# A change to a kernel

A Trainium2 kernel in raw Bass. Each change is traced through the code before it is run; then its result is given, and at the end why.

## The inputs

The reference program's inputs, by name, type and shape:

~~~text
L0_attn_a_x: float32 [8, 512, 256]
L0_attn_a_Wq: float32 [256, 256]
L0_attn_a_Wk: float32 [256, 256]
L0_attn_a_Wv: float32 [256, 256]
L0_attn_a_Wo: float32 [256, 256]
L0_attn_a_Wbeta: float32 [16, 256]
L0_attn_a_rms_weight: float32 [256]
L0_attn_b_wq: float32 [256, 256]
L0_attn_b_bq: float32 [256]
L0_attn_b_wk: float32 [256, 256]
L0_attn_b_bk: float32 [256]
L0_attn_b_wv: float32 [256, 256]
L0_attn_b_bv: float32 [256]
L0_attn_b_wo: float32 [256, 256]
L0_attn_b_bo: float32 [256]
L0_ffn_W_exp: float32 [256, 1024]
L0_ffn_b_exp: float32 [1024]
L0_ffn_up_weights: float32 [10, 512, 2, 2]
L0_ffn_up_bias: float32 [1024]
L0_ffn_down_weights: float32 [10, 512, 2, 2]
L0_ffn_W_con: float32 [1024, 256]
L0_ffn_b_con: float32 [256]
L0_ffn_down_bias: float32 [256]
L1_attn_a_log_dt: float32 [256]
L1_attn_a_log_A_real: float32 [256, 32]
L1_attn_a_A_imag: float32 [256, 32]
L1_attn_a_C_real: float32 [256, 32]
L1_attn_a_C_imag: float32 [256, 32]
L1_attn_a_W: float32 [256, 256]
L1_attn_a_b: float32 [256]
L1_attn_b_W_in: float32 [256, 1288]
L1_attn_b_conv_w: float32 [768, 4]
L1_attn_b_conv_b: float32 [768]
L1_attn_b_dt_bias: float32 [8]
L1_attn_b_A_log: float32 [8]
L1_attn_b_norm_w: float32 [512]
L1_attn_b_W_out: float32 [512, 256]
L1_ffn_weight: float32 [256, 256]
L1_ffn_gate_w: float32 [8, 256]
L1_ffn_lora_U: float32 [8, 16, 256]
L1_ffn_lora_V: float32 [8, 256, 16]
~~~

## The kernel

This version passes the check below. Parts that the changes do not touch are left out, as marked.

~~~python
from contextlib import ExitStack
import concourse.bass as bass
from concourse import mybir
ALU = mybir.AluOpType
ACT = mybir.ActivationFunctionType
F32 = mybir.dt.float32
F32R = mybir.dt.float32r
AX = mybir.AxisListType
P = 128
B, S, D = 8, 512, 256
TPB = S // P
NT = B * TPB
KD = D // P
# ... lines 14 to 16 left out
class Core:
    def __init__(self, nc, ctx):
        self.nc, self.ctx, self.sems = nc, ctx, []
        sb = self.sbuf
        self.X = sb("X", [P, NT, D])
        self.bn = sb("bn", [P, NT, 6])
        self.mv = sb("mv", [P, NT, 2])
        self.rstd = sb("rstd", [P, NT])
        self.shift = sb("shift", [P, NT])
# ... lines 26 to 35 left out
    def sbuf(self, name, shape, ctx=None):
        return (ctx or self.ctx).enter_context(self.nc.sbuf_tensor(name, shape, F32))
    def halves(self, name, shape, ctx=None):
        return (ctx or self.ctx).enter_context(self.nc.sbuf_tensor(name, shape, F32R))
    def psum(self, name, shape, ctx=None):
        return (ctx or self.ctx).enter_context(self.nc.psum_tensor(name, shape, F32))
    def sem(self, name, ctx=None):
        handle = self.nc.alloc_semaphore(name)
        self.sems.append(handle)
        return handle
# ... lines 46 to 54 left out
        self.core = core
# ... lines 56 to 59 left out
        core = self.core
# ... lines 61 to 63 left out
        core = self.core
# ... lines 65 to 74 left out
def row_scales(nc, core, tag, aggregated=False, load=None):
# ... lines 76 to 88 left out
class Butterfly:
    def __init__(self, nc, core, sources):
        self.sources = sources
        self.offset = nc.sbuf_base
# ... lines 93 to 96 left out
        self.loaded = core.sem("bf_loaded")
# ... lines 98 to 102 left out
        self.up_d = nc.dram_tensor("bf_up_dram", [P, KD, HID], F32).ap()
        self.down_d = nc.dram_tensor("bf_down_dram", [P, HID // P, D], F32).ap()
# ... lines 105 to 108 left out
    def bring_back(self, sp, n):
        to, src = ((self.up, self.up_d), (self.down, self.down_d))[n]
# ... lines 111 to 124 left out
    def run(self, nc, pool):
# ... lines 126 to 135 left out
        for n in range(2 * NSTAGE):
            up = n < NSTAGE
            rows = [self.up[:, 0, :], self.up[:, 1, :], self.up_b[:, 0, :]] if up else [
# ... lines 139 to 158 left out
def ffn_prepare(nc, core, bf, up_bias, b_con, down_bias):
    with ExitStack() as ctx:
# ... lines 161 to 163 left out
        loaded = core.sem("fp_loaded")
# ... lines 165 to 169 left out
        NH = HID // P
        @block.sync
        def _(sp):
            sp.dma_start(bf.bias_h[:], up_bias).then_inc(ub_in, 16)
# ... lines 174 to 201 left out
class FeedForward:
    NH = HID // P
    RING = 4
    TWICE = 8
    def __init__(self, nc, core, bf, tag, tile, h_lo, psT, psH, psY, back=()):
        self.nc, self.core, self.bf, self.back = nc, core, bf, back
        self.shared = len(psT) == 1
        self.psT, self.psH, self.psY = psT + psY[1:] if self.shared else psT, psH, psY
        NH = self.NH
# ... lines 211 to 213 left out
        self.xn = tile("xn", [P, TPB, D], F32)
# ... lines 215 to 219 left out
        sem = lambda n: core.sem(f"{tag}_{n}")
        self.xn_done, self.xb_done, self.tr_done = sem("xn_done"), sem("xb_done"), sem("tr_done")
# ... lines 222 to 228 left out
    def tensor(self, pe, between):
        nc, psT, psH, psY, NH = self.nc, self.psT, self.psH, self.psY, self.NH
        def turn(b):
            for k in range(KD):
# ... lines 233 to 236 left out
                for j in range(TPB):
                    if k == 0:
                        pe.wait_ge(self.xn_done, TPB * b + j + 1)
# ... lines 240 to 242 left out
        def expand(b, m):
            if NH * b + m >= 2:
                pe.wait_ge(self.h_done, NH * b + m - 1)
            cols = slice(m * P, (m + 1) * P)
# ... lines 247 to 252 left out
        def contract(b, j):
# ... lines 254 to 257 left out
            rows = slice(j * P, (j + 1) * P)
# ... lines 259 to 279 left out
    def scalar(self, act, between):
        nc, core, psT, psH, NH = self.nc, self.core, self.psT, self.psH, self.NH
        def normalize(b, j):
            if b and j == 0:
                act.wait_ge(self.tr_done, KD * b)
            t = TPB * b + j
            nc.scalar.activation(self.xn[:, j, :], core.X[:, t, :], ACT.Identity, bias=core.shift[:, t:t + 1],
                                 scale=core.rstd[:, t:t + 1]).then_inc(self.xn_done, 1)
        def take_turned(b):
            for k in range(KD):
# ... lines 290 to 292 left out
                nc.scalar.activation(self.x_hi[:, k, :], psT[k], ACT.Identity).then_inc(self.x_hi_done, 1)
# ... lines 294 to 296 left out
        for b in range(B):
            for m in range(NH):
# ... lines 299 to 302 left out
                gelu = lambda out: nc.scalar.activation(out, psH[m % 2], ACT.Gelu, bias=self.bf.bias_h[:, m:m + 1])
# ... lines 304 to 307 left out
                gelu(self.h[:, n % self.RING, :]).then_inc(self.h_done, 1)
# ... lines 309 to 313 left out
    def vector(self, dve, between, after_rows=lambda b, j: None):
        nc, core, bf, psT, psY, NH = self.nc, self.core, self.bf, self.psT, self.psY, self.NH
        tt = nc.vector.tensor_tensor
        def split_up(k):
            nc.vector.tensor_copy(self.up_hi[:, k, :], bf.up[:, k, :]).then_inc(self.up_hi_done, 1)
            dve.wait_ge(self.up_hi_done, k + 1)
            tt(self.up_lo[:, k, :], bf.up[:, k, :], self.up_hi[:, k, :], ALU.subtract).then_inc(self.up_done, 1)
        def split_down(n):
            half = slice(n * NH // 2, (n + 1) * NH // 2)
            nc.vector.tensor_copy(self.down[:, half, 0, :], bf.down[:, half, :]).then_inc(self.down_hi_done, 1)
            dve.wait_ge(self.down_hi_done, n + 1)
            tt(self.down[:, half, 1, :], bf.down[:, half, :], self.down[:, half, 0, :],
               ALU.subtract).then_inc(self.down_done, 1)
        def rest_of_turned(b):
            for k in range(KD):
                dve.wait_ge(self.x_hi_done, KD * b + k + 1)
                tt(self.x_lo[:, k, :], psT[k], self.x_hi[:, k, :], ALU.subtract).then_inc(self.x_lo_done, 1)
        def parts_of_hidden(b, m):
# ... lines 332 to 336 left out
            tt(self.h_lo[:, m, :], self.h[:, n % self.RING, :], self.h_hi[:, m, :],
               ALU.subtract).then_inc(self.h_lo_done, 1)
        def add_rows(b, j):
            t = TPB * b + j
            dve.wait_ge(self.xn_done, t + 1)
            tt(core.X[:, t, :], core.X[:, t, :], bf.bias_y[:], ALU.add).then_inc(self.xb_done, 1)
            dve.wait_ge(self.y_ps, t + 1)
            dve.wait_ge(self.xb_done, t + 1)
            tt(core.X[:, t, :], psY[j % 2][:, 0:D], core.X[:, t, :], ALU.add).then_inc(self.x_done, 1)
            dve.wait_ge(self.x_done, t + 1)
            nc.vector.bn_stats(core.bn[:, t, :], core.X[:, t, :]).then_inc(self.bn_done, 1)
        for loaded in self.back[0:1]:
# ... lines 349 to 352 left out
        for loaded in self.back[1:2]:
# ... lines 354 to 401 left out
        self.loaded = core.sem("mx_loaded")
# ... lines 403 to 408 left out
def mixture_stage(nc, core, mx, tag, beside=None, out=None):
    with ExitStack() as ctx:
        ER = E_LORA * R_LORA
        G = E_LORA
        xn = core.sbuf(f"{tag}_xn", [P, TPB, D], ctx)
# ... lines 414 to 422 left out
        sem = lambda n: core.sem(f"{tag}_{n}", ctx)
        xn_done, tr_done, xnT_done, tg_ps, b_ps, max_done, shifted, exp_done = (
            sem("xn_done"), sem("tr_done"), sem("xnT_done"), sem("tg_ps"), sem("b_ps"), sem("max_done"),
# ... lines 426 to 435 left out
        if out is not None:
            @block.sync
            def _(sp):
                to = out.rearrange("b (t p) d -> p (b t) d", p=P)
                for n in range(2 * B):
                    sp.wait_ge(x_done, n + 1)
                    sp.dma_start(to[:, 2 * n:2 * n + 2, :], core.X[:, 2 * n:2 * n + 2, :]).then_inc(stored, 16)
                sp.wait_ge(stored, 16 * 2 * B)
        @block.scalar
        def _(act):
            def normalize(b):
                if b:
                    act.wait_ge(tr_done, KD * b)
                for j in range(TPB):
                    t = TPB * b + j
                    nc.scalar.activation(xn[:, j, :], core.X[:, t, :], ACT.Identity, bias=core.shift[:, t:t + 1],
                                         scale=core.rstd[:, t:t + 1]).then_inc(xn_done, 1)
            def copy_turned(b):
                for k in range(KD):
# ... lines 455 to 457 left out
                    nc.scalar.activation(xnT[:, b % 2, k, :], psT[k][:], ACT.Identity).then_inc(xnT_done, 1)
# ... lines 459 to 461 left out
            for b in range(B):
# ... lines 463 to 471 left out
                nc.scalar.activation(tgT[:], psT[0][:], ACT.Identity).then_inc(tgT_done, 1)
        @block.tensor
        def _(pe):
            def turn(b):
                for k in range(KD):
# ... lines 477 to 480 left out
                    for j in range(TPB):
                        if k == 0:
                            pe.wait_ge(xn_done, TPB * b + j + 1)
# ... lines 484 to 530 left out
        def _(dve):
            def add_rows(b, h):
                t = TPB * b + 2 * h
                dve.wait_ge(y_ps, 2 * b + h + 1)
                dve.wait_ge(xn_done, TPB * (b + 1))
                nc.vector.tensor_tensor(core.X[:, t:t + 2, :], psB[:, b % 2, h], core.X[:, t:t + 2, :],
                                        ALU.add).then_inc(x_done, 1)
            def statistics(b):
                if out is not None:
                    return
                for j in range(TPB):
                    dve.wait_ge(x_done, 2 * b + j // 2 + 1)
                    nc.vector.bn_stats(core.bn[:, TPB * b + j, :], core.X[:, TPB * b + j, :]).then_inc(bn_done, 1)
# ... lines 544 to 547 left out
            for b in range(B):
                dve.wait_ge(tg_ps, b + 1)
                nc.vector.tensor_reduce(gmax[:], pair[:, :, :, ER:], AX.X, ALU.max).then_inc(max_done, 1)
# ... lines 551 to 553 left out
                nc.vector.tensor_tensor(gate[:], pair[:, :, :, ER:], spread(gmax[:], [P, 2, 2, G], 3),
                                        ALU.subtract).then_inc(shifted, 1)
# ... lines 556 to 558 left out
                nc.vector.tensor_reduce(gsum[:], gate4, AX.X, ALU.add).then_inc(sum_done, 1)
# ... lines 560 to 579 left out
CPT = P // NMODE
NMT = D // CPT
NJ = 32
NI = S // NJ
NF = S // P
HB = S // 2
NFT = HB // P
ROUND = 1.5 * 2.0 ** 23
PI = 3.141592653589793
class LongConv:
    def __init__(self, nc, core, ctx, sources):
        self.sources = sources
        self.fwd = core.sbuf("lc_fwd", [P, TPB, S], ctx)
        self.fwd_in, self.loaded = core.sem("lc_fwd_in"), core.sem("lc_loaded")
    def allocate_spectrum(self, core, ctx):
        right = lambda n, s: ctx.enter_context(core.nc.sbuf_tensor(n, s, F32, side="right"))
        self.k = right("lc_k", [P, 2, NFT, 4, D])
# ... lines 597 to 602 stand in the diff
        _, inv, w_t, b = self.sources
        sp.dma_start(self.inv[:], inv.rearrange("(k p) n -> p k n", p=P)).then_inc(self.loaded, 16)
        sp.dma_start(self.w[:], w_t.rearrange("(k p) n -> p k n", p=P)).then_inc(self.loaded, 16)
        sp.dma_start(self.b[:], b.unsqueeze(0).broadcast_to([P, D])).then_inc(self.loaded, 16)
class ConvTaps:
    DT, AR, DR, DI, MAG, SIN, COS, TURN, RN, FR, ABS, T0, T1, NRE, NIM, DEN = range(16)
    LDT, LAR, AIM, CRE, CIM = range(5)
    EXPS, DECAYS, ROOTS, POWERS, TAPS = 2, 5, 11, 14, 22
    RATES, MAGS, PHASES, TURNS, SPREAD, READY = 7, 9, 12, 17, 48, 52
    def __init__(self, nc, core, ctx, lc, sources):
        self.lc, self.sources = lc, sources
        self.par = core.sbuf("ck_par", [P, 5, NMT], ctx)
# ... lines 615 to 626 left out
        self.loaded = core.sem("ck_loaded")
# ... lines 628 to 635 left out
    def tensor(self, nc, pe, b, m):
# ... lines 637 to 642 left out
        for t in range(m * per, (m + 1) * per):
            strip = slice(t % TPB * NJ, (t % TPB + 1) * NJ)
# ... lines 645 to 649 left out
    def move_taps(self, nc, act):
        act.wait_ge(self.k_ps, 1)
        to = self.kT.rearrange("p k (u q c) -> p q u k c", q=TPB, c=CPT)
        taps = self.psK[:].rearrange("p u (r k c) -> p r u k c", r=TPB, c=CPT)
        for q in range(TPB):
            for r in range(TPB):
                nc.scalar.activation(to[r * NJ:(r + 1) * NJ, q], taps[q * NJ:(q + 1) * NJ, r],
                                     ACT.Identity).then_inc(self.kT_done, 1)
    def load(self, sp):
# ... lines 659 to 662 left out
        self.lc.load_forward(sp)
    def spread_taps(self, nc, act, q):
        f = (self.f_re, self.f_im)[q]
        to = self.fm[:, q].rearrange("p t (i c) -> p t i c", c=CPT)
        for c in range(CPT):
            nc.scalar.activation(to[:, :, :, c], f[:], ACT.Identity, scale=self.chan[:, c:c + 1]).then_inc(self.act_n, 1)
    def scalar(self, nc, act, b):
# ... lines 670 to 681 left out
        if b == 2:
            act.wait_ge(self.vec, self.PHASES)
            a(v[:, self.SIN, :], v[:, self.FR, :], ACT.Sin, scale=2 * PI).then_inc(self.act_n, 1)
            a(v[:, self.ABS, :], v[:, self.FR, :], ACT.Abs).then_inc(self.act_n, 1)
            a(f[:, 2, :], f[:, 0, :], ACT.Sin, scale=2 * PI).then_inc(self.act_n, 1)
            a(f[:, 3, :], f[:, 0, :], ACT.Abs).then_inc(self.act_n, 1)
            act.wait_ge(self.act_n, self.ROOTS - 2)
            a(v[:, self.COS, :], v[:, self.ABS, :], ACT.Sin, scale=-2 * PI,
              bias=self.half_pi[:]).then_inc(self.act_n, 1)
            a(f[:, 3, :], f[:, 3, :], ACT.Sin, scale=-2 * PI, bias=self.half_pi[:]).then_inc(self.act_n, 1)
        if b == 3:
# ... lines 693 to 695 left out
            a(g_im[:], g_im[:], ACT.Sin, scale=2 * PI).then_inc(self.act_n, 1)
            a(g_re[:], g_re[:], ACT.Sin, scale=-2 * PI, bias=self.half_pi[:]).then_inc(self.act_n, 1)
# ... lines 698 to 703 left out
    def vector(self, nc, dve, b, j):
# ... lines 705 to 753 left out
        if b == 2 and j > 2:
            step(tt(g_im[:, half(j - 3)], g_im[:, half(j - 3)], g_re[:, half(j - 3)], ALU.subtract))
# ... lines 756 to 780 left out
        if at == (4, 2):
            step(tt(self.f_re[:], f3[0], f3[1], ALU.subtract))
# ... lines 783 to 786 left out
        if at == (5, 0):
            step(stt(self.f_im[:], f3[0], -1.0, f3[1], ALU.mult, ALU.subtract))
# ... lines 789 to 795 left out
def conv_spectra(nc, core, lc, ck, scales_tag):
    with ExitStack() as ctx:
        kT = ck.kT
        psF = core.psum("cs_psF", [P, 2, 512], ctx)
        f_ps = core.sem("cs_f_ps", ctx)
        f_out = core.sem("cs_f_out", ctx)
        scales = RowScales(core, scales_tag, ctx)
        block = ctx.enter_context(nc.Block())
        @block.sync
        def _(sp):
            lc.load(sp)
        @block.tensor
        def _(pe):
            pe.wait_ge(lc.fwd_in, 16)
            pe.wait_ge(ck.kT_done, TPB * TPB)
            for m in range(2 * NF):
                if m >= 2:
                    pe.wait_ge(f_out, m - 1)
                h = m // NF
                taps = range(TPB) if h else range(TPB // 2)
                for k in taps:
                    row = k if h else k + TPB // 2
                    last = nc.tensor.matmul(psF[:, m % 2, 0:D], lc.fwd[:, row, (m % NF) * P:(m % NF + 1) * P],
                                            kT[:, k, :], start=(k == 0), stop=(k == taps[-1]))
                last.then_inc(f_ps, 1)
# ... lines 821 to 826 stand in the diff
            for m in range(2 * NF):
                h, c, ft = m // NF, m % NF // NFT, m % NFT
                k = lc.k[:, h, ft]
                src = psF[:, m % 2, 0:D]
                dve.wait_ge(f_ps, m + 1)
                if c == 0:
                    nc.vector.tensor_copy(k[:, 0, :], src)
                    nc.vector.tensor_copy(k[:, 3, :], src).then_inc(f_out, 1)
# ... lines 835 to 848 stand in the diff
        sem = lambda n: core.sem(f"{tag}_{n}", ctx)
# ... lines 850 to 855 stand in the diff
        @block.scalar
        def _(act):
            def normalize(i):
# ... lines 859 to 869 stand in the diff
                    normalize(i + 1)
# ... lines 871 to 891 stand in the diff
                if i == 0 and u == 0:
                    pe.wait_ge(lc.loaded, 48)
                pe.wait_ge(y_done, 8 * (i + 1))
                pe.wait_ge(g_done, max(4 * i + u - 1, 0))
                for blk in range(2):
                    for n, (c, ft) in enumerate((c, ft) for c in range(2) for ft in range(NFT)):
                        last = nc.tensor.matmul(psY[:, u % 2, blk * HB:(blk + 1) * HB],
                                                y[:, i % 2, blk, ft, c, b * D + dk * P:b * D + (dk + 1) * P],
# ... lines 900 to 911 stand in the diff
                    if i < PAIRS:
                        transform(i, s)
                    if i:
                        inverse(i - 1, s)
                    if i and s == 2:
                        project(i - 1, 0)
                    if i > 1 and s == 0:
                        project(i - 2, 1)
            project(PAIRS - 1, 1)
        @block.gpsimd
        def _(pool):
            def add(out, a, b):
                return nc.gpsimd.tensor_tensor(out, a, b, ALU.add)
            for i in range(PAIRS):
                for s, (ft, blk) in enumerate(steps):
                    halves = lambda q: prod[:, s % 2, q].rearrange("p r c b d -> p r c (b d)")
                    pool.wait_ge(prod_done, 4 * i + s + 1)
                    if i >= 2 and s == 0:
                        pool.wait_ge(c_ps, 4 * (i - 1))
                    if blk == 0:
                        add(y[:, i % 2, 0, ft], halves(0)[:, :, 0], halves(0)[:, :, 1]).then_inc(y_done, 2)
                        add(y[:, i % 2, 1, ft], halves(1)[:, :, 0], halves(1)[:, :, 1]).then_inc(part_done, 1)
                    else:
                        add(part[:], halves(0)[:, :, 0], halves(0)[:, :, 1]).then_inc(part_done, 1)
                        pool.wait_ge(part_done, 2 * (2 * i + ft + 1))
                        add(y[:, i % 2, 1, ft], y[:, i % 2, 1, ft], part[:]).then_inc(y_done, 2)
                for b in range(2):
                    for t in tiles(i, b):
                        if t == 2 * i * TPB:
                            pool.wait_ge(xn_done, 8 * (i + 1))
                            pool.wait_ge(lc.loaded, 48)
                        add(core.X[:, t, :], core.X[:, t, :], lc.b[:]).then_inc(xb_done, 1)
        @block.vector
        def _(dve):
            def products(i, s):
                ft, blk = steps[s]
                dve.wait_ge(f_ps, 4 * i + s + 1)
# ... lines 949 to 952 left out
                for q in range(2 - blk):
                    for r in range(2):
                        last = nc.vector.tensor_tensor(
                            prod[:, s % 2, q, r], psF[:, s % 2].rearrange("p c (b d) -> p c b d", b=2),
                            lc.k[:, q, ft, 2 * r:2 * r + 2, :].unsqueeze(2).broadcast_to([P, 2, 2, D]), ALU.mult)
                last.then_inc(prod_done, 1)
            def update(i, b):
                dve.wait_ge(o_ps, 2 * i + b + 1)
                for j, t in enumerate(tiles(i, b)):
                    dve.wait_ge(xb_done, t + 1)
                    nc.vector.tensor_tensor(core.X[:, t, :], psO[:, j // 2, j % 2, :], core.X[:, t, :],
                                            ALU.add).then_inc(x_done, 1)
                for t in tiles(i, b):
                    dve.wait_ge(x_done, t + 1)
                    nc.vector.bn_stats(core.bn[:, t, :], core.X[:, t, :]).then_inc(bn_done, 1)
# ... lines 968 to 977 stand in the diff
                        update(i - 2, 1)
            update(PAIRS - 1, 1)
def conv_constants():
    import numpy as np
    l = np.arange(-HB, HB)[:, None]
    f = np.arange(HB)[None, :]
    turn = np.pi * (((2 * f + 1) * l) % (2 * S)) / S
    fwd = np.concatenate([np.cos(turn), -np.sin(turn)], 1)
    inv = fwd[HB:].T / HB
    index = np.concatenate([np.arange(NJ), NJ * np.arange(NI).reshape(TPB, NI // TPB).T.reshape(-1)])
    chan = np.arange(P)[:, None] // NMODE == np.arange(CPT)[None, :]
    return [np.ascontiguousarray(a.astype(np.float32)) for a in (fwd, inv, index, chan)]
NH = 16
HD = D // NH
PAD = 32
HPT = P // PAD
NG_H = NH // HPT
# ... lines 995 to 1000 left out
def distance_attention_stage(nc, core, bf, tag, wq, wk, bq, bk, wv, bv, wo, bo, sel):
    with ExitStack() as ctx:
        sbf = lambda n, s: core.sbuf(f"{tag}_{n}", s, ctx)
        sb16 = lambda n, s: ctx.enter_context(nc.sbuf_tensor(f"{tag}_{n}", s, BF16))
        parts_d = nc.dram_tensor(f"{tag}_parts_dram", [B * 2 * KD * 3, P, S], BF16).ap()
        lens_d = nc.dram_tensor(f"{tag}_lens_dram", [B, 3, 2 * NH, S], BF16).ap()
# ... lines 1007 to 1013 left out
        sq = bf.up[:].rearrange("p k (a s) -> p (k a) s", s=S)
        xn = bf.up[:, 0, :].rearrange("p (j d) -> p j d", d=D)
        oT = bf.down[:].rearrange("p (g two) d -> p g (two d)", two=2)
        xnT = sbf("xnT", [P, KD, S])
        raw = sbf("raw", [P, S])
        rest = sbf("rest", [P, S])
        parts = sb16("parts", [P, 2, 3, S])
        lens = sb16("lens", [P, 3, S])
        stack = sb16("stack", [P, 2, 2, HPT, S])
        va = sbf("va", [P, 2, TPB, NH * VW + PAD - VW])
        at_dist = nc.sbuf_base
        dist = sbf("dist", [P, 2, HPT, TPB, S])
        mq = sbf("mq", [P, 2, HPT, TPB])
        at_weights = nc.sbuf_base
        pT = sbf("pT", [P, HPT, 2, 2, S])
# ... lines 1029 to 1033 left out
        psO = core.psum(f"{tag}_psO", [P, 512], ctx)
        free = dist[:, 1].rearrange("p i q s -> p (i q s)")
        sq0 = free[:, 0:2 * KD * S].rearrange("p (k s) -> p k s", s=S)
        xn0 = free[:, 2 * KD * S:2 * KD * S + TPB * D].rearrange("p (j d) -> p j d", d=D)
        word, half = 4, HPT * TPB * S * 4
        at_rows = at_dist + half + (2 * KD * S + TPB * D) * word
        places = {"up_hi": at_weights, "up_lo": at_weights + KD * HID * word, "down": at_weights + 2 * KD * HID * word,
                  "h_hi": at_dist, "h_lo": at_dist + half // 2, "xn": at_rows, "x_hi": at_rows + TPB * D * word,
                  "x_lo": at_rows + (TPB * D + KD * S) * word, "h": at_rows + (TPB * D + 2 * KD * S) * word}
        tile = lambda n, shape, dtype: nc.alloc_sbuf_tensor_at(f"f1_{n}", shape, dtype, offset=places[n])
        ffn = FeedForward(nc, core, bf, "f1", tile, places["h_lo"], [psO[:]], [psT[:, 0, n, :] for n in range(2)],
                          [psT[:, 1, n, :] for n in range(2)])
        sem = lambda n: core.sem(f"{tag}_{n}", ctx)
        loaded, va_set, nbq_done = sem("loaded"), sem("va_set"), sem("nbq_done")
        ring_in, ring_out = sem("ring_in"), sem("ring_out")
        xn_done, sq_done, first_done, rest_done, second_done, split_done = (
            sem("xn_done"), sem("sq_done"), sem("first_done"), sem("rest_done"), sem("second_done"), sem("split_done"))
# ... lines 1051 to 1121 left out
        def _(sp):
# ... lines 1123 to 1133 left out
            def store(b, p):
                sp.wait_ge(split_done, at(b, NPR, p + 1))
                core.behind(sp)
                sp.dma_start(parts_d[bass.ds(at(b, NPR * 3, p * 3), 3)].rearrange("k p s -> p k s"),
                             parts[:, p % 2]).then_inc(parts_out[p % 2], 16)
# ... lines 1139 to 1193 left out
        def _(pe):
# ... lines 1195 to 1198 left out
            def score(b, own, g, i, q):
                to, gg = fill(b, ("s", g, i, q)), g % NG_H
# ... lines 1201 to 1228 left out
            def turn_rows(b, own, k):
                to = fill(b, ("trx", k))
                if k == 0:
                    pe.wait_ge(xn_done, at(own, TPB, TPB))
                for j in range(TPB):
                    rows = (xn0 if b is None else xn)[:, j, k * P:(k + 1) * P]
                    last = turn(to[:, j * P:(j + 1) * P], rows, core.ident[:])
                last.then_inc(ring_in, 1)
            def project(b, p):
                to = fill(b, ("pj", p))
# ... lines 1239 to 1243 left out
            def lengths(b, own):
                to = fill(b, ("len",))
# ... lines 1246 to 1250 left out
            def project_v(b, j):
                to = fill(b, ("v", j))
# ... lines 1253 to 1256 left out
            def out_turn(b, own, j):
                to = fill(b, ("ot", j))
# ... lines 1259 to 1263 left out
            def out_turn_back(b, j):
                to = fill(b, ("tb", j))
# ... lines 1266 to 1269 left out
            def out_project(b, j):
                to = fill(b, ("y", j))
# ... lines 1272 to 1405 left out
        def _(act):
            a = nc.scalar.activation
            def normalise(b):
                core.apart(act)
                for j in range(TPB):
                    t = at(b, TPB, j)
                    a((xn0 if b[0] is None and b[1] == 0 else xn)[:, j, :], core.X[:, t, :], ACT.Identity, bias=core.shift[:, bass.ds(t, 1)],
                      scale=core.rstd[:, bass.ds(t, 1)]).then_inc(xn_done, 1)
# ... lines 1414 to 1506 left out
        def _(dve):
            tt, copy, ts = nc.vector.tensor_tensor, nc.vector.tensor_copy, nc.vector.tensor_scalar
            def scale(first, end, n):
# ... lines 1510 to 1528 left out
            def take_projection(b, own, p):
# ... lines 1530 to 1532 left out
                scale, bias = (-2.0, nbq[:, p:p + 1]) if p < KD else (1.0, bqk[:, 1, p - KD:p - KD + 1])
# ... lines 1534 to 1696 left out
        self.loaded = core.sem("sw_loaded")
# ... lines 1698 to 1706 left out
def state_space_stage(nc, core, tag, sw):
    with ExitStack() as ctx:
# ... lines 1709 to 1711 left out
        xn = sbf("xn", [P, TPB, D])
# ... lines 1713 to 1734 left out
        psY = core.psum(f"{tag}_psY", [P, 512], ctx)
        psO = core.psum(f"{tag}_psO", [P, 512], ctx)
        sem = lambda n: core.sem(f"{tag}_{n}", ctx)
        loaded, cleared, scaled = sw.loaded, sem("cleared"), sem("scaled")
        a_exp = sem("a_exp")
        xn_done, tr_done, xnT_done = sem("xn_done"), sem("tr_done"), sem("xnT_done")
        p_ps, p_done, tap, conv_done, silu_done = sem("p_ps"), sem("p_done"), sem("tap"), sem("conv_done"), sem("silu_done")
        dt_ps, dt_step, dt_act, cs_ps = sem("dt_ps"), sem("dt_step"), sem("dt_act"), sem("cs_ps")
        x_ps, g_ps, c_ps = sem("x_ps"), sem("g_ps"), sem("c_ps")
        xdt_done, xdec_done, g_done, l_done, lexp_done, m_done = (
# ... lines 1745 to 1749 left out
        yT_ps, yT_done, o_ps, x_done = sem("yT_ps"), sem("yT_done"), sem("o_ps"), sem("x_done")
# ... lines 1751 to 1897 left out
        def _(act):
            a = nc.scalar.activation
            def normalise(b):
                if b:
                    act.wait_ge(tr_done, b * KD)
                for j in range(TPB):
                    t = b * TPB + j
                    a(xn[:, j, :], core.X[:, t, :], ACT.Identity, bias=core.shift[:, t:t + 1],
                      scale=core.rstd[:, t:t + 1]).then_inc(xn_done, 1)
# ... lines 1907 to 1945 left out
            def back(b, u, more):
# ... lines 1947 to 1951 left out
                def decays(n):
# ... lines 1953 to 1955 left out
                    for h in range(HM):
                        last = a(lt[:, n % 2, h, :], psC[:, h // 4, (h % 4) * P:(h % 4 + 1) * P], ACT.Relu,
                                 bias=dv[:, CS, n, h:h + 1], scale=-1.0)
# ... lines 1959 to 2147 left out
CT = 16
# ... lines 2149 to 2151 left out
def delta_inputs(nc, core, tag, x, ident, w_qk, w_vb, feat, tok_nbk, beside, cleared):
    with ExitStack() as ctx:
# ... lines 2154 to 2157 left out
        xn = sbf("xn", [P, 4, D])
# ... lines 2159 to 2164 left out
        parts = [sbf(f"part{n}", [P, 2, 4, P // CT, 4, CT]) for n in range(4)]
# ... lines 2166 to 2169 left out
        sem = lambda n: core.sem(f"{tag}_{n}", ctx)
        qk_in, vb_in = sem("qk_in"), sem("vb_in")
        xn_done, tr_done, xnT_done = sem("xn_done"), sem("tr_done"), sem("xnT_done")
# ... lines 2173 to 2196 left out
        def _(sp):
# ... lines 2198 to 2206 left out
            rows = tok_nbk.rearrange("(j p) g i f -> j p i g f", p=P)
# ... lines 2208 to 2488 left out
def delta_scan(nc, core, tag, kx, feat, tok_nbk, wo, rms_w, masks, beside):
    with ExitStack() as ctx:
        sbf = lambda n, s: core.sbuf(f"{tag}_{n}", s, ctx)
        G, Q, H = 4, 32, 2
# ... lines 2493 to 2529 left out
        psO = psDO[0][:, 256:512].rearrange("p (j g t) -> p j g t", j=G, g=G)
        psM = [ps(f"psM{h}", [P, 2, G, G // H, Q])[:, 0] for h in range(H)]
        al = ps("al", [P, 512])
        psY = ps("psY", [P, 512])
        sem = lambda n: core.sem(f"{tag}_{n}", ctx)
        masks_in, loaded, wo_done, eps_set, cleared, zeroed = (
            sem("masks_in"), sem("loaded"), sem("wo_done"), sem("eps_set"), sem("cleared"), sem("zeroed"))
# ... lines 2537 to 2539 left out
        x_ps, q_ps, b_ps, w_ps, o1_ps, e_ps, m_ps, o_ps, y_ps = (
            sem("x_ps"), sem("q_ps"), sem("b_ps"), sem("w_ps"), sem("o1_ps"), sem("e_ps"), sem("m_ps"),
            sem("o_ps"), sem("y_ps"))
# ... lines 2543 to 2558 left out
        def _(sp):
# ... lines 2560 to 2567 left out
            def load_kx(c):
                for h in range(2 * G):
                    rows = slice(h * HD, (h + 1) * HD)
                    sp.dma_start(flat(kx[rows, h]), k_d[c][rows].rearrange("p j n -> p (j n)")).then_inc(kx_in, 16)
# ... lines 2572 to 2586 left out
            def turn(ch, more):
# ... lines 2588 to 2597 left out
                ch.wait(sp, o_ps, 1, 0)
# ... lines 2599 to 2624 left out
        def _(pe):
# ... lines 2626 to 2640 left out
            def within(ch):
# ... lines 2642 to 2646 left out
                last.then_inc(o_ps, 1)
# ... lines 2648 to 2742 left out
        def _(act):
# ... lines 2744 to 2754 left out
            def keys(ch):
# ... lines 2756 to 2758 left out
                a(split(wg[:, :, 1, :]), ng[ch.n // 2 % 2][:, :, ch.u], ACT.Identity).then_inc(wn_done, 1)
                ch.wait(act, q_ps, 1, 0)
                for e in range(2):
                    a(split(nbm[:, :, e, :]), ng[ch.n // 2 % 2][:, :, ch.u], ACT.Identity, scale=par[:, e:e + 1]).then_inc(nbm_done, 1)
            def take_out(ch):
                pos = ch.cc * CT
                ch.wait(act, o_ps, 1, 1)
                a(oTb[:, ch.j % 2, :, pos:pos + CT], psO.rearrange("p j g t -> p (j g) t"),
                  ACT.Identity).then_inc(oe_done, 1)
            def tile_ready(y, u, back):
# ... lines 2769 to 2771 left out
                a(oT[:, u], src, ACT.Identity).then_inc(oT_done, 1)
                a(osq[:, u], src, ACT.Square).then_inc(osq_done, 1)
            def root(y, u):
                y.wait(act, y_ps, 1, 1)
                a(r[:, u:u + 1], (psY, al)[u][:, D:D + 1], ACT.Sqrt, scale=1.0 / D, bias=eps6[:]).then_inc(root_done, 1)
            def turn(ch, more):
                ch.wait(act, wt_done, 1, 1)
                ch.wait(act, w_ps, 1, 0)
                for e in range(2):
                    a(wtm[:, :, e, :], wg[:, :, 0, :], ACT.Identity, scale=par[:, e:e + 1]).then_inc(wtm_done, 1)
# ... lines 2782 to 2784 left out
                a(window(pb, 7, [[8, 6], [48, 13]]), window(bg, 3 * Q + 2, [[1, 6], [Q, 13]]),
                  ACT.Identity).then_inc(pb_done, 1)
                a(window(pb, 14 * 48 + 15, [[16, 8], [128, 7]]), window(bg, 9 * Q + 8, [[1, 8], [Q, 7]]),
                  ACT.Identity).then_inc(pb_done, 1)
# ... lines 2789 to 2821 left out
        def _(dve):
# ... lines 2823 to 2833 left out
            def solve(ch):
# ... lines 2835 to 2837 left out
                for p in range(CT // 2):
                    s, lo = 2 * p, 2 * p + 1
# ... lines 2840 to 2845 left out
                    else:
# ... lines 2847 to 2855 left out
                        red(window(al, at(lo, s), [[AL + 1, nx], [AL, nt]]),
                            window(pb, first - s, [[row + col, nx], [row, nt], [1, s + 1]]), AX.X, ALU.add).then_inc(sol, 1)
                        n += 1
                    if nx == 2:
                        step(n)
                        own_col = window(al, at(lo + 1, lo), [[AL, nt - 1], [1, 1]])
                        stt(own_col, window(bg, CT + s + (lo + 1) * Q, [[Q, nt - 1], [1, 1]]),
                            window(al, at(lo, s), [[1, 1]]), own_col, ALU.mult, ALU.add).then_inc(sol, 1)
# ... lines 2864 to 2883 left out
            def turn(ch, more):
# ... lines 2885 to 2891 left out
                if ch.n:
                    ch.wait(dve, x_ps, 1, 1)
                    tt(residual, vT[:, :, ch.u], psX, ALU.subtract).then_inc(wt_done, 1)
# ... lines 2895 to 2914 left out
                ch.wait(dve, o_ps, 1, 0)
# ... lines 2916 to 2940 left out
def hybrid_layers_program(nc, x, ident, w_qk, w_vb, d_wo, rms_w, par, before, own,
                          w_exp, b_exp, w_con_t, up_w, down_w, up_bias, b_con, down_bias,
                          wq, wk, bq, bk, wv, bv, a_wo, bo, sel,
                          fwd, inv, conv_wt, conv_bias, modes, index, chan,
                          weight_t, gate_t, u_t, v,
                          w_in, conv_w, conv_b, dt_bias, a_log, norm_w, w_out, upto, out):
    with ExitStack() as ctx:
        core = Core(nc, ctx)
        tok_nbk = nc.dram_tensor("tok_nbk", [S, 4, 4, P], F32).ap()
        feat = [nc.dram_tensor(f"feat_{n}", [S // CT // 2, P, 4, P], F32).ap() for n in ("k", "q", "nbk", "v")]
        with ExitStack() as ffn_ctx:
            core.ctx = ffn_ctx
            bf = Butterfly(nc, core, [w_exp, b_exp, w_con_t, up_w, down_w])
            core.ctx = ctx
            with ExitStack() as delta_ctx:
                bf.allocate_folding(core, delta_ctx)
                kx = core.sbuf("ds_kx", [P, 8, 4, 2, 4, CT], delta_ctx)
                delta_inputs(nc, core, "di", x, ident, w_qk, w_vb, feat, tok_nbk, bf, kx)
                delta_scan(nc, core, "ds", kx, feat, tok_nbk, d_wo, rms_w, (par, before, own), bf)
                ffn_prepare(nc, core, bf, up_bias, b_con, down_bias)
            row_scales(nc, core, "r1")
            distance_attention_stage(nc, core, bf, "a1", wq, wk, bq, bk, wv, bv, a_wo, bo,
                                     sel)
            row_scales(nc, core, "r3", True)
            core.clear_semaphores()
            lc = LongConv(nc, core, ffn_ctx, (fwd, inv, conv_wt, conv_bias))
            with ExitStack() as taps_ctx:
                ck = ConvTaps(nc, core, taps_ctx, lc, (modes, index, chan))
# ... lines 2969 to 2975 stand in the diff
        sw = StateSpaceWeights(core, w_in, conv_w, conv_b, dt_bias, a_log, norm_w, w_out, upto)
        mixture_stage(nc, core, mx, "m1", sw)
        row_scales(nc, core, "r6", True)
        state_space_stage(nc, core, "s1", sw)
        row_scales(nc, core, "r7")
        mixture_stage(nc, core, mx, "m2", out=out)
def kernel(**inputs):
    import numpy as np
    import concourse.bacc as _bacc
    from concourse import mybir as _mybir
    from concourse.bass_utils import run_bass_kernel_spmd as _run
# ... lines 2987 to 2991 left out
    par, before, own = delta_constants()
    fwd, inv, index, chan = conv_constants()
    sel = attention_constants()
    laid = dict(
# ... lines 2996 to 3002 left out
        sel=sel, fwd=fwd, inv=inv, conv_wt=c("W").T, conv_bias=c("b"),
# ... lines 3004 to 3023 left out
~~~

## The check

Each version is built for the chip and then run in the instruction-level simulator with its race detector on. The run must end, and the outputs must be finite and agree with the reference within bounds. A version can fail by a data race, a semaphore race, a deadlock, NaN or inf, wrong values, a read of memory that it has not written, or a refusal by the build. The simulator fills memory that was never written with NaN and refuses most reads of bytes that still belong to an earlier tile.

## Change 1, to the kernel above

~~~diff
--- before.py
+++ after.py
@@ -597,6 +597,22 @@
         self.inv = right("lc_inv", [P, NF, HB])
         self.w = right("lc_w", [P, KD, D])
         self.b = right("lc_b", [P, D])
+        parts = lambda n, s: ctx.enter_context(core.nc.sbuf_tensor(n, s, F32R, side="right"))
+        self.fwd_hi, self.fwd_lo = parts("lc_fwd_hi", [P, TPB // 2, S]), parts("lc_fwd_lo", [P, TPB // 2, S])
+        self.w_hi, self.w_lo = parts("lc_w_hi", [P, KD, D]), parts("lc_w_lo", [P, KD, D])
+        self.fwd_hi_done, self.fwd_done = core.sem("lc_fwd_hi_done"), core.sem("lc_fwd_done")
+        self.w_hi_done, self.w_done = core.sem("lc_w_hi_done"), core.sem("lc_w_done")
+    def high_parts(self, nc, act):
+        act.wait_ge(self.fwd_in, 16)
+        nc.scalar.activation(self.fwd_hi[:], self.fwd[:, TPB // 2:, :], ACT.Identity).then_inc(self.fwd_hi_done, 1)
+        act.wait_ge(self.loaded, 48)
+        nc.scalar.activation(self.w_hi[:], self.w[:], ACT.Identity).then_inc(self.w_hi_done, 1)
+    def low_parts(self, nc, dve):
+        dve.wait_ge(self.fwd_hi_done, 1)
+        nc.vector.tensor_tensor(self.fwd_lo[:], self.fwd[:, TPB // 2:, :], self.fwd_hi[:],
+                                ALU.subtract).then_inc(self.fwd_done, 1)
+        dve.wait_ge(self.w_hi_done, 1)
+        nc.vector.tensor_tensor(self.w_lo[:], self.w[:], self.w_hi[:], ALU.subtract).then_inc(self.w_done, 1)
     def load_forward(self, sp):
         sp.dma_start(self.fwd[:], self.sources[0].rearrange("(k p) n -> p k n", p=P)).then_inc(self.fwd_in, 16)
     def load(self, sp):
@@ -821,6 +837,7 @@
         @block.scalar
         def _(act):
             scales.scalar(nc, act)
+            lc.high_parts(nc, act)
         @block.vector
         def _(dve):
             scales.vector(nc, dve, aggregated=True)
@@ -835,14 +852,20 @@
                 else:
                     nc.vector.tensor_scalar(k[:, 1, :], src, -1.0, None, ALU.mult)
                     nc.vector.tensor_copy(k[:, 2, :], src).then_inc(f_out, 1)
-def conv_stage(nc, core, lc, tag):
+                if m == NF:
+                    lc.low_parts(nc, dve)
+def conv_stage(nc, core, lc, bf, tag):
     with ExitStack() as ctx:
         PAIRS = B // 2
-        xn = core.sbuf(f"{tag}_xn", [P, 2, TPB, 2, D], ctx)
+        xn = core.sbuf(f"{tag}_xn", [P, 2, 2, D], ctx)
+        xn_hi = core.halves(f"{tag}_xn_hi", [P, 2, TPB, 2, D], ctx)
+        xn_lo = core.halves(f"{tag}_xn_lo", [P, 2, TPB, 2, D], ctx)
         prod = core.sbuf(f"{tag}_prod", [P, 2, 2, 2, 2, 2, D], ctx)
         part = core.sbuf(f"{tag}_part", [P, 2, 2 * D], ctx)
         y = core.sbuf(f"{tag}_y", [P, 2, 2, NFT, 2, 2 * D], ctx)
-        g = core.sbuf(f"{tag}_g", [P, 2, 2, KD, S], ctx)
+        g = core.sbuf(f"{tag}_g", [P, 2, S], ctx)
+        g_hi = nc.alloc_sbuf_tensor_at(f"{tag}_g_hi", [P, 2, KD, S], F32R, offset=bf.offset)
+        g_lo = nc.alloc_sbuf_tensor_at(f"{tag}_g_lo", [P, 2, KD, S], F32R, offset=bf.offset + 2 * KD * S * 4)
         psF = core.psum(f"{tag}_psF", [P, 2, 2, 512], ctx)
         psY = core.psum(f"{tag}_psY", [P, 2, 512], ctx)
         psO = core.psum(f"{tag}_psO", [P, 2, 2, D], ctx)
@@ -850,6 +873,7 @@
         xn_done, f_ps, prod_done, part_done, y_done, c_ps, g_done, o_ps, xb_done, x_done, bn_done = (
             sem("xn_done"), sem("f_ps"), sem("prod_done"), sem("part_done"), sem("y_done"), sem("c_ps"),
             sem("g_done"), sem("o_ps"), sem("xb_done"), sem("x_done"), sem("bn_done"))
+        xn_lo_done, g_lo_done = sem("xn_lo_done"), sem("g_lo_done")
         block = ctx.enter_context(nc.Block())
         steps = [(ft, blk) for ft in range(NFT) for blk in range(2)]
         tiles = lambda i, b: [(i * 2 + b) * TPB + j for j in range(TPB)]
@@ -859,11 +883,14 @@
                 if i >= 2:
                     act.wait_ge(f_ps, 4 * (i - 1))
                 for k in range(TPB):
+                    if TPB * i + k >= 2:
+                        act.wait_ge(xn_lo_done, TPB * i + k - 1)
                     for b in range(2):
                         t = (i * 2 + b) * TPB + k
-                        nc.scalar.activation(xn[:, i % 2, k, b, :], core.X[:, t, :], ACT.Identity,
-                                             bias=core.shift[:, t:t + 1],
-                                             scale=core.rstd[:, t:t + 1]).then_inc(xn_done, 1)
+                        for to in (xn[:, k % 2, b, :], xn_hi[:, i % 2, k, b, :]):
+                            last = nc.scalar.activation(to, core.X[:, t, :], ACT.Identity, bias=core.shift[:, t:t + 1],
+                                                        scale=core.rstd[:, t:t + 1])
+                        last.then_inc(xn_done, 1)
             normalize(0)
             for i in range(PAIRS):
                 if i + 1 < PAIRS:
@@ -871,21 +898,29 @@
                 for u in range(2 * KD):
                     b, k = u // KD, u % KD
                     act.wait_ge(c_ps, 4 * i + u + 1)
-                    if i >= 2:
-                        act.wait_ge(o_ps, 2 * (i - 2) + b + 1)
-                    nc.scalar.activation(g[:, i % 2, b, k, :], psY[:, u % 2, :], ACT.Gelu).then_inc(g_done, 1)
+                    if 4 * i + u >= 2:
+                        act.wait_ge(g_lo_done, 4 * i + u - 1)
+                    nc.scalar.activation(g[:, u % 2, :], psY[:, u % 2, :], ACT.Gelu)
+                    if i and k == 0:
+                        act.wait_ge(o_ps, 2 * (i - 1) + b + 1)
+                    nc.scalar.activation(g_hi[:, b, k, :], psY[:, u % 2, :], ACT.Gelu).then_inc(g_done, 1)
         @block.tensor
         def _(pe):
             def transform(i, s):
                 ft, blk = steps[s]
                 pe.wait_ge(prod_done, max(4 * i + s - 1, 0))
+                if i == 0 and s == 0:
+                    pe.wait_ge(lc.fwd_done, 1)
                 for c in range(2):
+                    out, m = psF[:, s % 2, c, :], c * NFT + ft
                     for k in range(2):
-                        pe.wait_ge(xn_done, 8 * i + 4 * blk + 2 * (k + 1))
-                        m = c * NFT + ft
-                        last = nc.tensor.matmul(psF[:, s % 2, c, :], lc.fwd[:, TPB // 2 + k, m * P:(m + 1) * P],
-                                                xn[:, i % 2, 2 * blk + k].rearrange("p b d -> p (b d)"),
-                                                start=(k == 0), stop=(k == 1))
+                        pe.wait_ge(xn_lo_done, 4 * i + 2 * blk + k + 1)
+                        hi = xn_hi[:, i % 2, 2 * blk + k].rearrange("p b d -> p (b d)")
+                        lo = xn_lo[:, i % 2, 2 * blk + k].rearrange("p b d -> p (b d)")
+                        cols = slice(m * P, (m + 1) * P)
+                        nc.tensor.matmul(out, lc.fwd_hi[:, k, cols], hi, start=(k == 0), stop=False)
+                        nc.tensor.matmul(out, lc.fwd_hi[:, k, cols], lo, start=False, stop=False)
+                        last = nc.tensor.matmul(out, lc.fwd_lo[:, k, cols], hi, start=False, stop=(k == 1))
                 last.then_inc(f_ps, 1)
             def inverse(i, u):
                 b, dk = u // KD, u % KD
@@ -900,12 +935,17 @@
                                                 lc.inv[:, c * NFT + ft, :], start=(n == 0), stop=(n == 2 * NFT - 1))
                 last.then_inc(c_ps, 1)
             def project(i, b):
-                pe.wait_ge(g_done, 4 * i + KD * (b + 1))
+                pe.wait_ge(g_lo_done, 4 * i + KD * (b + 1))
                 pe.wait_ge(x_done, 4 * (2 * i + b))
+                if i == 0 and b == 0:
+                    pe.wait_ge(lc.w_done, 1)
                 for j in range(TPB):
+                    out, rows = psO[:, j // 2, j % 2, :], slice(j * P, (j + 1) * P)
                     for k in range(KD):
-                        last = nc.tensor.matmul(psO[:, j // 2, j % 2, :], g[:, i % 2, b, k, j * P:(j + 1) * P],
-                                                lc.w[:, k, :], start=(k == 0), stop=(k == KD - 1))
+                        nc.tensor.matmul(out, g_hi[:, b, k, rows], lc.w_hi[:, k, :], start=(k == 0), stop=False)
+                        nc.tensor.matmul(out, g_hi[:, b, k, rows], lc.w_lo[:, k, :], start=False, stop=False)
+                        last = nc.tensor.matmul(out, g_lo[:, b, k, rows], lc.w_hi[:, k, :],
+                                                start=False, stop=(k == KD - 1))
                 last.then_inc(o_ps, 1)
             for i in range(PAIRS + 1):
                 for s in range(4):
@@ -968,10 +1008,26 @@
                 for t in tiles(i, b):
                     dve.wait_ge(bn_done, t + 1)
                     nc.vector.bn_aggr(core.mv[:, t, :], core.bn[:, t, :])
+            def rest_of_rows(i, k):
+                dve.wait_ge(xn_done, 8 * i + 2 * (k + 1))
+                if i >= 2 and k == 0:
+                    dve.wait_ge(f_ps, 4 * (i - 1))
+                nc.vector.tensor_tensor(xn_lo[:, i % 2, k], xn[:, k % 2], xn_hi[:, i % 2, k],
+                                        ALU.subtract).then_inc(xn_lo_done, 1)
+            def rest_of_gelu(i, u):
+                dve.wait_ge(g_done, 4 * i + u + 1)
+                nc.vector.tensor_tensor(g_lo[:, u // KD, u % KD, :], g[:, u % 2, :], g_hi[:, u // KD, u % KD, :],
+                                        ALU.subtract).then_inc(g_lo_done, 1)
+            for k in range(TPB):
+                rest_of_rows(0, k)
             for i in range(PAIRS + 1):
                 for s in range(4):
                     if i < PAIRS:
                         products(i, s)
+                    if i + 1 < PAIRS:
+                        rest_of_rows(i + 1, s)
+                    if i:
+                        rest_of_gelu(i - 1, s)
                     if i and s == 3:
                         update(i - 1, 0)
                     if i > 1 and s == 1:
@@ -2969,7 +3025,7 @@
                 ffn_stage(nc, core, bf, "f2", ck)
                 lc.allocate_spectrum(core, ffn_ctx)
                 conv_spectra(nc, core, lc, ck, "r4")
-            conv_stage(nc, core, lc, "c1")
+            conv_stage(nc, core, lc, bf, "c1")
         core.clear_semaphores()
         mx = MixtureWeights(nc, core)
         row_scales(nc, core, "r5", True, lambda sp: mx.load(sp, weight_t, gate_t, u_t, v))
~~~

### Trace

1. Hunks in order.
 - LongConv: adds F32R right-side buffers lc_fwd_hi/lo [P,2,512] and lc_w_hi/lo [P,2,256], four semaphores, `high_parts` on ScalarE and `low_parts` on VectorE.
 - conv_spectra scalar block: calls `lc.high_parts`.
 - conv_spectra vector block: calls `lc.low_parts` at m == NF.
 - conv_stage buffers: xn shrinks to [P,2,2,D]; xn_hi and xn_lo are [P,2,4,2,D]; g shrinks to [P,2,S]; g_hi and g_lo are placed at `bf.offset`.
 - Semaphores: xn_lo_done and g_lo_done are new.
 - normalize: two activations per (k,b), plus a wait on xn_lo_done.
 - gelu loop: two Gelus per u, with waits on g_lo_done and o_ps.
 - transform and project: three F32R matmuls per product, with waits on the lo semaphores, fwd_done and w_done.
 - vector block: adds `rest_of_rows` and `rest_of_gelu`, with their places in the main loop.
 - program: passes `bf`.

2. Space. HID is 1024, since `bf.up[:, 0, :]` is viewed as (j d) with 4·256 elements.
 - Core: X 32768, bn 768, mv 256, rstd 128, shift 128, ident about 512, giving 34560 bytes.
 - Butterfly: up 8192, down 8192, bias_h 32, bias_y 1024, giving 17440. fwd is 8192.
 - Right side: k 16384, inv 4096, w 2048, b 1024, and new parts 4096+4096+2048+2048, giving 35840.
 - conv_stage: xn 4096, xn_hi 16384, xn_lo 16384, prod 32768, part 4096, y 32768, g 4096, giving 110592.
 - The sum is 206624 bytes, against about 212992 usable by the Trainium skill's SBUF page. About 6 KiB remains, less any small constants in lines left out. Space gives no reason for a refusal.

3. Do g_hi and g_lo hit live bytes? They take 8192 bytes each from `bf.offset`, 16384 together, which is the size of up plus down. The exact layout is in lines 93 to 96, left out, but bf stays allocated in ffn_ctx, and f2, its last user, ended its block before. Each slice of g_hi and g_lo is written before project reads it.

4. high_parts and low_parts. ScalarE waits `fwd_in` 16 and `loaded` 48; the three DMAs of `lc.load(sp)` give 48 in the same block, and they do not depend on ScalarE. VectorE waits fwd_hi_done 1, then w_hi_done 1, after its copies for m = 4. PE meanwhile needs only f_out, and VectorE resumes once ScalarE finishes. No cycle exists here. Every operand of the new matmuls is F32R and is written as F32R by ScalarE or VectorE.

5. xn slots. For n = 4i+k, ScalarE writes `xn[:, k % 2]` after `wait_ge(xn_lo_done, n - 1)`, so rows n-2 have been consumed. n = 2 waits for 1, n = 5 for 4 and n = 15 for 14. `last.then_inc(xn_done, 1)` sits at the b level, so there are still 2 per k and 8 per pair, and GpSimd's `8 * (i + 1)` still matches. xn_hi and xn_lo slot i%2 is reused after f_ps ≥ 4(i-1), which covers all four transforms of pair i-2.

6. psY and g. PE refills psY[n%2] at g_done ≥ n-1, and the increment rides on the second Gelu, after both reads in ScalarE's FIFO. g slot n%2 is reused at g_lo_done ≥ n-1. g_hi of b is rewritten after o_ps ≥ 2(i-1)+b+1, which is project(i-1,b). g_lo is written after g_done for the same u, so it inherits that wait. The data ordering holds.

7. Are the queue orders compatible? ScalarE's program, with PAIRS = 4:
 - normalize(0), with xn_done reaching 8.
 - i = 0: normalize(1), with xn_done reaching 16, then Gelu u = 0,1,2,3 of pair 0.
 - i = 1: normalize(2), whose first increments are 17 and 18.
 VectorE's program:
 - rest_of_rows(0,0..3), with xn_lo_done reaching 4.
 - i = 0: products(0,s) then rest_of_rows(1,s), s = 0..3.
 - i = 1, s = 0: products(1,0), rest_of_rows(2,0), rest_of_gelu(0,0).

8. First trips. transform(0,0) needs xn_lo_done 1 and 2 and fwd_done 1, all present. products(0,0) needs f_ps 1. rest_of_rows(1,0) needs xn_done 10; ScalarE's normalize(1) k = 0 needs xn_lo_done 3, already met. k = 2 needs 5, supplied by rest_of_rows(1,0). k = 3 needs 6, supplied by rest_of_rows(1,1). This round completes with xn_done 16 and xn_lo_done 8.

9. Next trip. PE runs transform(1,0), giving f_ps 5, and VectorE runs products(1,0). It then reaches `dve.wait_ge(xn_done, 8 * i + 2 * (k + 1))` with i = 2, k = 0, that is xn_done ≥ 18. The value is 16, and only normalize(2) can raise it.

10. Can ScalarE reach normalize(2)? It must first issue the four Gelus of pair 0. u = 0 and u = 1 carry no g_lo_done wait and run once inverse(0,0) and inverse(0,1) give c_ps 1 and 2. At u = 2, `if 4 * i + u >= 2: act.wait_ge(g_lo_done, 4 * i + u - 1)` demands g_lo_done ≥ 1. The first increment comes from rest_of_gelu(0,0), which VectorE issues after rest_of_rows(2,0). VectorE is stopped at xn_done ≥ 18.

11. Could another engine break this? xn_done is incremented only in normalize, and g_lo_done only in rest_of_gelu. Both streams are in program order, and a blocked wait holds back what follows on that engine. PE and GpSimd raise neither semaphore. The cycle is closed: VectorE waits for normalize(2), behind Gelu u = 2, which waits for rest_of_gelu(0,0), behind VectorE's wait. It depends on no timing.

12. Remaining place: project(0,0) sits at i = 1, s = 2 and waits g_lo_done 2, so it lies behind the same stall. Its w_done was raised in the earlier block.

13. Weighing: the shapes, space and slot-reuse waits hold where they are printed. The certain fault is the cross wait between ScalarE's order (pair 0 Gelus, then normalize(2)) and VectorE's order (rest_of_rows(2,0), then rest_of_gelu(0,0)). The forecast is a deadlock in conv_stage at i = 1, s = 0, with xn_done at 16 against 18 and g_lo_done at 0 against 1.

Verdict before the run: it deadlocks (chance of passing: 3 in 100).

### Result

The version deadlocked.

~~~text
DeadlockException: Deadlock detected!
simulate(): machine quiescent with 8 timeline(s) still parked — deadlock:
  Core 0: DVE waits for ACT, ACT waits for DVE.
  The program has branches, so an instruction said to be still to come may never run.
  Core 0: DVE is stuck at I-24867 (EventSemaphore, just before kernel.py:1015): c1_xn_done (Sem137) is 16 and must be >= 18. ACT I-23983 (Activation, kernel.py:891) would add 1, but comes 7 instructions after I-23974, where ACT is stuck; 15 more instructions would add to it.
  Core 0: ACT is stuck at I-23974 (Activation, kernel.py:903): c1_g_lo_done (Sem149) is 0 and must be >= 1. DVE I-24870 (TensorTensor, kernel.py:1019) would add 1, but comes 2 instructions after I-24867, where DVE is stuck; 15 more instructions would add to it.
  Core 0: SP is stuck at I-25192 (EventSemaphore): barrier_Pool_Activation_PE_DVE_SP_release (Sem97) is 0 and must be >= 1. PL I-25195 (EventSemaphore) would add 4, but comes 63 instructions after I-24751, where PL is stuck; 8 more instructions would add to it.
  Core 0: PL is stuck at I-24751 (TensorTensor, kernel.py:964): c1_prod_done (Sem139) is 5 and must be >= 6. DVE I-24875 (TensorTensor, kernel.py:995) would add 1, but comes 5 instructions after I-24867, where DVE is stuck; 10 more instructions would add to it.
  Core 0: PE is stuck at I-24231 (EventSemaphore, just before kernel.py:945): c1_g_lo_done (Sem149) is 0 and must be >= 2. DVE I-24870 (TensorTensor
~~~

## Trying a fix

Steps 9 to 11 found this fault: DVE's `c1_xn_done` is 16 against 18, ACT's `c1_g_lo_done` is 0 against 1. ACT finishes all four Gelus before the next `normalize`, so VectorE must finish four `rest_of_gelu` before any `rest_of_rows(i + 1, k)`; swapping within a step is insufficient.

~~~diff
--- before.py
+++ after.py
@@ -1025,8 +1025,9 @@
                     if i < PAIRS:
                         products(i, s)
-                    if i + 1 < PAIRS:
-                        rest_of_rows(i + 1, s)
                     if i:
                         rest_of_gelu(i - 1, s)
+                    if i + 1 < PAIRS and s == 3:
+                        for k in range(TPB):
+                            rest_of_rows(i + 1, k)
                     if i and s == 3:
                         update(i - 1, 0)
~~~

Every `rest_of_gelu(i - 1, s)` now precedes the rows that need `normalize(i + 1)`, matching ScalarE. `transform(i + 1, 0)` still finds its rows, issued at the end of trip i, and `project(i - 1, 0)` still precedes `update(i - 1, 0)`. Counts, waits and space are unchanged. The remaining risk is a race or wrong value hidden behind the stall, or a wait in the left-out lines of `products`; the printed orders show none. Chance of passing: 88 in 100.

The patched version passed the check.

The run confirms that the stall is gone and no race or wrong value shows; the patched version was not run on a chip. The patch cures the fault but adds more order than needed. The cause's "must finish four" is false: `act.wait_ge(g_lo_done, 4 * i + u - 1)` needs only the first two of the pair at u = 3. Spreading the row splits over steps is given up; ScalarE's `normalize` and Gelu order could be mended instead.

## Why change 1 failed

The deciding rule is that a blocked wait holds back everything later in its engine's stream, so two engines deadlock where each holds the increment that the other waits for behind its own blocked wait. The code shows this, and the Trainium skill's page on debugging hangs names unsatisfiable semaphore waits as a cause. Before the change ScalarE had the same order, but VectorE had neither `rest_of_rows` nor `rest_of_gelu`, so ScalarE waited for no such increment. A chip would hang too (not run).

The trace in hindsight. The forecast was right, and steps 9 to 11 decided it. The recount of step 2 gives 206624 bytes again, but that step rests on the left-out ident size and small constants, and step 3 on the left-out butterfly layout and the left-out f2. The deadlock alone does not settle step 3. The pass of the patched version, which leaves the new buffers and `high_parts`/`low_parts` untouched, settles it for the check, not for the chip.

To carry over. When a change adds a wait between engines inside a software pipeline, write out each engine's program order for the first trips and follow each wait to the increment that ends it and to the waits in front of that increment. No such chain may lead back to the wait where it began.
